# A change to a kernel

A Trainium2 kernel in raw Bass. Each change is traced through the code before it is run; then its result is given, and at the end why.

## The inputs

From the reference program:

~~~python
kernel_name = 'mk_gnn_resnorm_d2_gnn_r64_b82a0f'
~~~

The reference program's inputs, by name, type and shape:

~~~text
x: float32 [100000, 64]
src: int32 [25000]
dst: int32 [25000]
edge_type_50: int32 [25000]
L0_gnn_W1: float32 [64, 64]
L0_gnn_b1: float32 [64]
L0_gnn_W2: float32 [64, 64]
L0_gnn_b2: float32 [64]
L0_gnn_gamma: float32 [64]
L0_gnn_beta: float32 [64]
L0_gnn_eps: float32 [1]
L1_gnn_w0_rel: float32 [50, 4, 16, 16]
L1_gnn_w0_root: float32 [64, 64]
L1_gnn_b0: float32 [64]
L1_gnn_w1_rel: float32 [50, 4, 16, 16]
L1_gnn_w1_root: float32 [64, 64]
L1_gnn_b1: float32 [64]
L1_gnn_w2_rel: float32 [50, 64, 64]
L1_gnn_w2_root: float32 [64, 64]
L1_gnn_b2: float32 [64]
~~~

## The kernel

This version passes the check below. Parts that the changes do not touch are left out, as marked.

~~~python
import numpy as np
import concourse.bass as bass
from concourse import mybir
from contextlib import ExitStack
F32 = mybir.dt.float32
BF16 = mybir.dt.bfloat16
I32 = mybir.dt.int32
ALU = mybir.AluOpType
ACT = mybir.ActivationFunctionType
AX = mybir.AxisListType
N, E, D, R = 100000, 25000, 64, 50
L = 3
P = 128
T = 8
TE = -(-E // (P * T)) * T
EP = P * TE
PE_FULL = E // TE
GE = TE // T
TS = -(-(E // P + R) // T) * T
NS = P * TS
# ... lines 21 to 26 left out
W = T * D
REC = 4
WD = D + REC
BIG = 1 << 23
BINS = 10
DIGIT = 5
RADIX = 1 << DIGIT
PASSES = -(-(N - 1).bit_length() // DIGIT)
# ... lines 35 to 40 stand in the diff
def pairs(n):
    return [list(range(i, min(i + 2, n))) for i in range(0, n, 2)]
SLOT_STEPS = pairs(GS)
SUM_STEPS = pairs(GE)
STEPS = len(SLOT_STEPS) + len(SUM_STEPS)
MIXED = L * STEPS
# ... lines 47 to 53 left out
def norm_round(stage, i, us):
    return i * width(stage) + us[0][0] if stage in ("mix", "fin") else i
def norm_cols(us):
    return slice(us[0][0] * T, us[0][0] * T + T * len(us))
# ... lines 58 to 61 left out
        self.sem, self.base = {}, {}
# ... lines 63 to 68 left out
    def at(self, name, stage, count):
        return self.base[name, stage] + count
def rounds(eng, n, u, body, last=P):
# ... lines 72 to 78 left out
def build(nc, x, src, dst, etype, W1, b1, W2, b2, gamma, beta, eps, w0_rel, w0_root, b0, w1_rel,
          w1_root, c1, w2_rel, w2_root, c2, out):
    ctx = ExitStack()
    with ctx:
        def sb(name, shape, dt=F32):
            return ctx.enter_context(nc.sbuf_tensor(name, shape, dt))
        def dram(name, shape, dt=F32):
            return nc.dram_tensor(name, shape, dt, kind="Internal").ap()
        def sem(name):
            return ctx.enter_context(nc.semaphore(name))
        src_x = dram("src_x", (EP, D))
        dst_x = dram("dst_x", (EP, D))
        dst_rows = [dram(f"dst_rows{l}", (EP, D)) for l in range(L)]
# ... lines 92 to 94 left out
        node_table = dram("node_table", (N, 1))
        edge_rec = dram("edge_rec", (E, 4), I32)
# ... lines 97 to 103 stand in the diff
        pick3 = sb("pick3", [P, P], BF16)
        fold = sb("fold", [P, D])
# ... lines 106 to 108 left out
        edge1 = sb("edge1", [P, TE])
# ... lines 110 to 115 left out
        root = [sb(f"root{l}", [P, P]) for l in range(L)]
# ... lines 117 to 119 left out
        bias3 = [sb(f"bias3_{k}", [P, W], BF16) for k in range(L + 1)]
# ... lines 121 to 132 left out
        last = sb("last", [P, TE])
        openk = sb("openk", [P, TE])
        slotf = sb("slotf", [P, TE])
# ... lines 136 to 152 left out
        relt = sb("relt", [HALF, 2])
# ... lines 154 to 156 left out
        endT = sb("endT", [D, P])
        carT = sb("carT", [D, P + 1])
        carry = sb("carry", [P, D])
# ... lines 160 to 162 left out
        vr = [sb(f"vr{u}", [P, W]) for u in range(U)]
        orow = [sb(f"orow{u}", [P, W]) for u in range(U)]
        ybn = sb("ybn", [P, GD * 6])
        mom = sb("mom", [P, 2, D])
        sums = sb("sums", [P, 12])
        st = sb("st", [P, U * T, 6])
        lns = sb("lns", [P, 6, U * T])
        lnb = sb("lnb", [P, U * T])
        st2 = sb("st2", [P, U * T, 6])
        lns2 = sb("lns2", [P, 6, U * T])
        lnb2 = sb("lnb2", [P, U * T])
# ... lines 174 to 179 left out
        ring_s = [sb(f"ring_s{h}", [P, W]) for h in range(2)]
        ring_d = [sb(f"ring_d{h}", [P, W]) for h in range(2)]
# ... lines 182 to 188 stand in the diff
        inv = sb("inv", [P, TS])
# ... lines 190 to 192 left out
        bank = [ctx.enter_context(nc.psum_tensor(f"bank{k}", [P, 512], F32)) for k in range(8)]
# ... lines 194 to 204 left out
        slots_t = [(aT[2], xT[2]), (aT[3], xT[3])]
        part = [vr[2], vr[3]]
        def edge_rows(a, g, n=1):
            return a.rearrange("(p t) d -> p (t d)", p=P)[:, bass.ds(g * W, W)]
# ... lines 209 to 213 left out
        def slot_view(l, g):
            return slot_rows[l].rearrange("(p t) w -> p t w", p=P)[:, g * T:(g + 1) * T, 0:D]
# ... lines 216 to 264 left out
        S, at = SG.sem, SG.at
# ... lines 266 to 275 left out
        s_wts = sem("weights_loaded")
# ... lines 277 to 292 left out
        s_key = sem("keys_moved")
        s_std = sem("y_std")
        slot_loaded = [sem(f"slot_loaded{h}") for h in range(RING)]
        fetched = [sem(f"fetched{h}") for h in range(RING)]
        s_turned, s_copied = sem("slots_turned"), sem("slots_copied")
        msg_sums, msg_ready = sem("msg_sums"), sem("msg_ready")
# ... lines 299 to 316 stand in the diff
            return d // 2, [(d % 2, P)]
# ... lines 318 to 320 left out
        def _(dve):
            steps = [0]
            def step(ins, name=None):
                steps[0] += 1
                ins.then_inc(s_dve, 1)
                dve.wait_ge(s_dve, steps[0])
                if name:
                    DV[name] = steps[0]
            tt, ts, stt, scan = dve.tensor_tensor, dve.tensor_scalar, dve.scalar_tensor_tensor, dve.tensor_tensor_scan
# ... lines 330 to 378 left out
                dve.tensor_copy(edge_s[0:n, :, 3], dsti[0:n, :]).then_inc(s_q["step"], 1)
# ... lines 380 to 406 left out
                dve.tensor_copy(reli[0:n, :], edge_s[0:n, :, 2]).then_inc(s_q["step"], 1)
# ... lines 408 to 430 left out
            step(stt(off[:, :], off[:, :], float(P), cross[:, :], ALU.mult, ALU.add))
            step(stt(off[:, :], off[:, :], -1.0, excl[:, :], ALU.add, ALU.subtract))
# ... lines 433 to 445 stand in the diff
            ts(long_open[:, :], bank[2][0:1, P:P + 1], 1.0, None, ALU.min)
# ... lines 447 to 471 left out
            def segment_sum(use):
                dve.wait_ge(S["agg_loaded"], at("agg_loaded", use, 16))
                with dve.Fori(0, D // 4) as i:
                    for k in range(4):
# ... lines 476 to 490 stand in the diff
                        for k in range(4):
                            col = aggv[:, :, bass.ds(i * 4 + k, 1)].rearrange("p t o -> p (t o)")
                            stt(col, openk[:, :], carry[:, bass.ds(i * 4 + k, 1)], col, ALU.mult, ALU.add).then_inc(S["carried"], 1)
                with dve.If(flag < 1):
                    short = orow[2][:, 0:SHORT * D].rearrange("p (t d) -> p t d", d=D)
                    tt(short, openk[:, 0:SHORT].unsqueeze(2).to_broadcast([P, SHORT, D]),
                       carry[:, :].unsqueeze(1).to_broadcast([P, SHORT, D]), ALU.mult).then_inc(S["carried"], 1)
                    dve.wait_ge(S["carried"], at("carried", use, 1))
                    tt(aggv[:, 0:SHORT, :], aggv[:, 0:SHORT, :], short, ALU.add).then_inc(S["carried"], 1)
                    dve.sem_inc(S["carried"], D - 2)
                dve.wait_ge(S["carried"], at("carried", use, D))
# ... lines 502 to 516 left out
                    dve.tensor_copy(xT[2 * b + 1][:, :], bank[4 * b + 2][:, :]).then_inc(s_e["copied"], 1)
# ... lines 518 to 556 left out
            for h in range(2):
# ... lines 558 to 564 stand in the diff
                    for j in range(T):
                        ins = dve.bn_stats(stats_[0:p, u * T + j, :], buf[u][0:p, j * D:(j + 1) * D])
                    ins.then_inc(S[seen], 1)
                c = lambda k: at(inner, stage, r * 4 + k)
                dve.wait_ge(S[seen], nth(seen, stage, i, us[-1][0]))
                me, m2e, mo, m2o = (stats_[:, q, k] for k in (1, 2, 4, 5))
                tt(small[:, 0, q], me, mo, ALU.add)
                tt(small[:, 1, q], me, mo, ALU.subtract)
                tt(small[:, 2, q], m2e, m2o, ALU.add).then_inc(S[inner], 1)
                dve.wait_ge(S[inner], c(1))
# ... lines 575 to 580 stand in the diff
                stt(nb[:, q], small[:, 0, q], -0.5, small[:, 5, q], ALU.mult, ALU.mult).then_inc(S[inner], 1)
                dve.wait_ge(S[inner], c(4))
                for u, p in us:
                    for j in range(T):
                        k = u * T + j
                        ins = ts(buf[u][0:p, j * D:(j + 1) * D], buf[u][0:p, j * D:(j + 1) * D], small[0:p, 5, k:k + 1],
                                 nb[0:p, k:k + 1], ALU.mult, ALU.add)
                    ins.then_inc(S[final], 1)
            LN1 = ("v_stats", "ln_step", "var_ready", "std_ready", "x1_ready")
            LN2 = ("v2_stats", "ln2_step", "var2_ready", "std2_ready", "out_ready")
            def sum_x(stage, i, us):
                for u, p in us:
                    if stage in FIRST:
                        dve.wait_ge(S["v2_ready"], free("v2_ready", stage, i, u))
                    else:
                        dve.wait_ge(S[f"stored{u}"], at(f"stored{u}", stage, 16 * (i + 1)))
                    dve.wait_ge(S["y_ready"], nth("y_ready", stage, i, u))
                    stt(vr[u][0:p, :], bank[2 * u][0:p, :], 0.0, xr[u][0:p, :], ALU.max, ALU.add).then_inc(S["v_ready"], 1)
                dve.wait_ge(S["v_ready"], nth_after_free("v_ready", stage, i, us[-1][0]))
# ... lines 600 to 603 left out
            def x1d(i, us):
                for u, p in us:
# ... lines 606 to 608 left out
                    stt(orow[u][:, :], xr[u][:, :], eps1[:, 0:1], agg_group(g), ALU.mult, ALU.add).then_inc(S["x0_ready"], 1)
# ... lines 610 to 613 left out
                dve.wait_ge(S[f"stored{u}"], at(f"stored{u}", "x1d", 16 + 16 * uses("x1d", u)))
# ... lines 615 to 621 stand in the diff
                    dve.wait_ge(S[sm], at(sm, stage, 16 * (i + 1)))
# ... lines 623 to 628 stand in the diff
                dense_out("dense", i, us)
            rounds(dve, DENSE_ONLY, U, dense, last=REST)
# ... lines 631 to 667 left out
            step(ins)
# ... lines 669 to 689 stand in the diff
                    row = slice(t * D, (t + 1) * D)
                    n = a * T + t
                    if t or g:
                        prev = sums[:, (t - 1) * D:t * D] if t else part[(a - 1) % 2][:, (T - 1) * D:T * D]
                        dve.wait_ge(joined, n)
                        ins = stt(sums[:, row], prev, keep[:, g * T + t:g * T + t + 1], rows[:, row], ALU.mult, ALU.add)
                    else:
# ... lines 697 to 733 stand in the diff
                    dve.wait_ge(S[f"scattered{u}"], at(f"scattered{u}", "fin", 16 + 16 * T * i))
                    dve.wait_ge(S[f"x1_loaded{u}"], at(f"x1_loaded{u}", "fin", 16 * (i + 1)))
                    tt(vr[u][:, :], agg[:, g * W:(g + 1) * W], aT[u][:, :], ALU.add).then_inc(S["v_final"], 1)
# ... lines 737 to 740 left out
        def _(sp):
# ... lines 742 to 767 left out
            for h in range(2):
                q = slice(h * D, (h + 1) * D)
                for tile, w in ((w1, W1), (w2, W2), (root[0], w0_root), (root[1], w1_root), (root[2], w2_root)):
                    sp.dma_start(tile[q, q], w[:, :]).then_inc(s_wts, 16)
                for tile, b in ((b1c, b1), (rootb[0], b0), (rootb[1], c1), (rootb[2], c2)):
                    sp.dma_start(tile[q, :], b.rearrange("(d o) -> d o", o=1)).then_inc(s_wts, 16)
# ... lines 774 to 787 stand in the diff
            with sp.Fori(0, GS) as g:
# ... lines 789 to 871 left out
            def load_slots(l, j):
                n = slot_no_of(l, j)
                if n >= RING:
                    sp.wait_ge(s_turned, n - RING + 1)
                if l:
                    m = slot_no_of(l - 1, j)
                    sp.wait_ge(base_out[m % 2], 16 * nth_use(m, 2))
# ... lines 879 to 885 stand in the diff
                    i, us = dense_at(d)
                    load_nodes("mix", i, us)
            def store_dense(d):
                if d >= 0:
                    i, us = dense_at(d)
# ... lines 891 to 896 stand in the diff
            sp.wait_ge(S["v_ready"], at("v_ready", "mix", U))
            load_dense(0)
            sp.wait_ge(s_dve, DV["slots_ready"])
            sp.dma_start(agg[:, :], dst_rows[0].rearrange("(p t) d -> p (t d)", p=P)).then_inc(dst_in, 16)
# ... lines 901 to 927 stand in the diff
                for u, _ in us:
                    if i:
                        sp.wait_ge(S["v_final"], at("v_final", "fin", U + (i - 1) * U + u + 1))
                    sp.dma_start(aT[u][:, :], edge_rows(dst_rows[0], i * U + u)).then_inc(S[f"x1_loaded{u}"], 16)
            rounds(sp, GE, U, load_x1)
        @block.gpsimd
        def _(pool):
# ... lines 935 to 938 left out
            for t_, v_ in ((srci, 0), (dsti, N), (reli, R), (dprev, -1)):
                pool.memset(t_[:, :], v_)
# ... lines 941 to 946 stand in the diff
            pool.iota(bins[:, :], [[1, R]], base=0, channel_multiplier=0, allow_small_or_imprecise_dtypes=True)
# ... lines 948 to 973 left out
                        pool.tensor_copy(ring_q[0:PE_FULL, :, :], edge_s[0:PE_FULL, bass.ds(g * T, T), :]).then_inc(s_q["copied"], 1)
# ... lines 975 to 1072 left out
            for u in range(U):
                pool.wait_ge(S[f"stored{u}"], at(f"stored{u}", "x1d", 16 + 16 * per_buffer(GE, U, u)))
# ... lines 1075 to 1080 stand in the diff
                    pool.wait_ge(slot_loaded[b], 16 * nth_use(n, RING))
                    for k in range(T):
                        pool.indirect_dma_start(
                            out=wide_flat[b][:, k * D:(k + 1) * D], out_offset=None, in_=dst_rows[l][:, :],
                            in_offset=bass.IndirectOffsetOnAxis(ap=lidx[:, j * T + k:j * T + k + 1], axis=0),
                            bounds_check=EP - 1, oob_is_err=False).then_inc(fetched[b], 16)
                for h in range(2):
                    pool.wait_ge(msg_out[h], 16 * per_buffer(slot_no_of(l + 1, 0), 2, h))
                for g in range(GE):
# ... lines 1090 to 1093 left out
                    for k in range(T):
                        pool.indirect_dma_start(
                            out=gath[b][:, k * D:(k + 1) * D], out_offset=None, in_=msg_rows[:, :],
                            in_offset=bass.IndirectOffsetOnAxis(ap=addr_i[:, g * T + k:g * T + k + 1], axis=0),
# ... lines 1098 to 1116 left out
        def _(act):
# ... lines 1118 to 1172 left out
            def dense(i, us):
# ... lines 1174 to 1179 left out
                for u, p in us:
                    act.wait_ge(S["out_ready"], nth("out_ready", "dense", i, u))
                    act.dma_start(node_rows(out, FIRST["dense"] + i * U + u, p), orow[u][0:p, :]).then_inc(S[f"stored{u}"], 16)
# ... lines 1183 to 1212 stand in the diff
                    u = us[0][0]
                    act.wait_ge(S["r0_ready"], nth("r0_ready", "mix", i, u))
                    act.activation(aT[u][:, :], bank[2 * u][:, :], ACT.Relu, bias=rootb[0][:, 0:1]).then_inc(S["r0_relu"], 1)
            def r1_relu(d):
                if d >= 0:
                    i, us = dense_at(d)
                    u = us[0][0]
                    act.wait_ge(S["r1_ready"], nth("r1_ready", "mix", i, u))
                    act.activation(xT[u][:, :], bank[2 * u + 1][:, :], ACT.Relu, bias=rootb[1][:, 0:1]).then_inc(S["r1_relu"], 1)
            def second_copy(d):
                if d >= 0:
                    copy_x1("mix", *dense_at(d))
            def second_std(d):
                if d >= 0:
                    root_std("mix", "var2_ready", "std2_ready", *dense_at(d), 1)
# ... lines 1228 to 1272 stand in the diff
            rounds(act, GE, U, final)
        @block.tensor
        def _(pe):
            mm = pe.matmul
            pe.sem_inc(S["x_turned"], U)
            step = [0]
            def done(ins):
# ... lines 1280 to 1296 left out
            pe.wait_ge(s_dve, DV["tile_rel"])
# ... lines 1298 to 1303 left out
            def turn(dest, rows, p):
                for j in range(4):
                    ins = pe.transpose(dest[:, j * p:(j + 1) * p], rows[0:p, j * P:(j + 1) * P], ident[0:p, 0:p])
                return ins
# ... lines 1308 to 1325 left out
            def rows_out(dest, lhs, w, bias, p):
                if bias is not None:
                    mm(dest[0:p, :], pick3[:, 0:p], bias[:, :], start=True, stop=False, skip_group_check=True)
                for j in range(4):
                    ins = mm(dest[0:p, j * P:(j + 1) * P], lhs[:, j * p:(j + 1) * p], w[:, :], start=bias is None,
                             stop=True, skip_group_check=True)
                return ins
            def stats(i, us):
                turn_x("stats", i, us)
                hidden("stats", i, us)
                for u, p in us:
                    pe.wait_ge(S["hid_relu"], at("hid_relu", "stats", i * U + u + 1))
# ... lines 1338 to 1350 stand in the diff
                    g = i * 2 + b
# ... lines 1352 to 1354 left out
                    turn(bank[4 * b + 2], xr[2 * b + 1], P).then_inc(s_e["turned"], 1)
# ... lines 1356 to 1434 left out
            def turn_slots(l, j):
# ... lines 1436 to 1485 stand in the diff
            def second_root(root_k, d):
# ... lines 1487 to 1536 stand in the diff
def kernel(**inputs):
# ... lines 1538 to 1549 left out
~~~

## The check

Each version is built for the chip and then run in the instruction-level simulator with its race detector on. The run must end, and the outputs must be finite and agree with the reference within bounds. A version can fail by a data race, a semaphore race, a deadlock, NaN or inf, wrong values, a read of memory that it has not written, or a refusal by the build. The simulator fills memory that was never written with NaN and refuses most reads of bytes that still belong to an earlier tile.

## Change 1, to the kernel above

~~~diff
--- before.py
+++ after.py
@@ -35,6 +35,8 @@
 HALF = TS // 2
 EPS = 1e-5
 SHORT = T
+HT = T // 2
+HW = HT * D
 SORTING = 3
 FASTER = 2 * SORTING
 RING = 4
@@ -97,7 +99,7 @@
         key_line = dram("key_line", (NS + 1,))
         agg = sb("agg", [P, TE * D])
         aggv = agg[:, :].rearrange("p (t d) -> p t d", d=D)
-        rel_w = sb("rel_w", [D, L * R * D])
+        rel_w = sb("rel_w", [D + 1, R * 2 * D])
         ident = sb("ident", [P, P])
         before = sb("before", [P, P])
         ones = sb("ones", [P, P])
@@ -182,7 +184,10 @@
         wide_flat = [sb(f"wide{h}", [P, T * WD]) for h in range(RING)]
         wide = [w[:, :].rearrange("p (t w) -> p t w", w=WD) for w in wide_flat]
         gath = [sb(f"gath{h}", [P, W]) for h in range(RING)]
-        dst_t = sb("dst_t", [P, W])
+        dst_t = [sb(f"dst_t{h}", [P, W]) for h in range(2)]
+        opened = sb("opened", [P, D])
+        open_f = sb("open_f", [P, 2])
+        open_pos = sb("open_pos", [P, 1], I32)
         idx_a = [sb(f"idx_a{h}", [P, T], I32) for h in range(U)]
         idx_b = [sb(f"idx_b{h}", [P, T], I32) for h in range(2)]
         val = [sb(f"val{h}", [P, T]) for h in range(U)]
@@ -299,18 +304,22 @@
         msg_out = [sem(f"msg_out{h}") for h in range(2)]
         base_ready, base_relu = sem("base_ready"), sem("base_relu")
         base_out = [sem(f"base_out{h}") for h in range(2)]
-        pre_turned, pre_copied, pre_rows, pre_done = (sem("pre_" + k) for k in ("turned", "copied", "rows", "done"))
+        pre_turned, pre_copied, pre_rows = (sem("pre_" + k) for k in ("turned", "copied", "rows"))
+        next_w = sem("next_weights")
+        open_got, open_fixed, open_put = sem("open_got"), sem("open_fixed"), sem("open_put")
         got = [sem(f"msgs_got{h}") for h in range(RING)]
         joined, added = sem("rows_joined"), sem("chunk_added")
         dst_in, dst_out = sem("dst_rows_in"), sem("dst_rows_out")
-        relu_v, relu_a = sem("dst_relu_vector"), sem("dst_relu_scalar")
         RADIX_STEPS = 2 + 2 * RADIX // 8 + 3 + 1 + 6 + 5 * RADIX // 8 - 1 + 2
         DV = {}
-        WTS = 16 * 34
+        WTS = 16 * 31
+        NEXT_W = (0, 6, 7)
         def slot_no_of(l, j):
             return l * GS + j
         def chunk_of(l, g):
             return l * GE + g
+        def dst_bank(g, k):
+            return bank[4 + 2 * (g % 2) + k]
         def nth_use(n, ring):
             return n // ring + 1
         def dense_at(d):
@@ -433,13 +442,18 @@
             for h in range(2):
                 step(ts(relge[:, :], tend[0:HALF, :], tile_no[:, h:h + 1], None, ALU.is_le))
                 step(dve.tensor_reduce(relt[:, h:h + 1], relge[:, :], AX.X, ALU.add))
-            step(ts(relt[:, :], relt[:, :], float(R - 1), float(D), ALU.min, ALU.mult), "tile_rel")
+            step(ts(relt[:, :], relt[:, :], float(R - 1), float(2 * D), ALU.min, ALU.mult), "tile_rel")
             place(step, relf, R, BINS)
             step(ts(tmpf[:, :], relf[:, :], float(R), float(BIG), ALU.is_ge, ALU.mult))
             step(tt(hi_i[:, :], slotf[:, :], tmpf[:, :], ALU.add))
             step(ts(lo_i[:, :], hi_i[:, :], P - 1, None, ALU.bitwise_and))
             step(ts(hi_i[:, :], hi_i[:, :], 7, None, ALU.logical_shift_right))
             step(stt(addr_i[:, :], lo_i[:, :], float(TS), hi_i[:, :], ALU.mult, ALU.add))
+            step(tt(slotf[:, :], last[:, :], openk[:, :], ALU.mult))
+            step(tt(slotf[:, :], slotf[:, :], edge1[:, :], ALU.mult))
+            step(dve.tensor_reduce(open_f[:, 0:1], slotf[:, :], AX.X, ALU.add))
+            step(ts(open_f[:, 1:2], open_f[:, 0:1], 0.0, float(BIG), ALU.is_equal, ALU.mult))
+            step(stt(open_pos[:, :], open_f[:, 0:1], -1.0, open_f[:, 1:2], ALU.add, ALU.add))
             dve.wait_ge(s_pe, 4)
             dve.tensor_copy(akT[:, :], bank[2][0:D, 0:P])
             dve.memset(carT[:, 0:1], 0.0)
@@ -476,15 +490,17 @@
                         col = aggv[:, :, bass.ds(i * 4 + k, 1)].rearrange("p t o -> p (t o)")
                         scan(col, keep[:, :], col, 0.0, ALU.mult, ALU.add).then_inc(S["scanned"], 1)
                 dve.wait_ge(S["scanned"], at("scanned", use, D))
-                carry_over(use)
-            def carry_over(use):
+                carry_rows(use, 4)
+                add_carry(use)
+            def carry_rows(use, turn):
                 dve.wait_ge(S["end_turned"], at("end_turned", use, 1))
-                dve.tensor_copy(endT[:, :], bank[4][0:D, 0:P]).then_inc(S["carry_step"], 1)
+                dve.tensor_copy(endT[:, :], bank[turn][0:D, 0:P]).then_inc(S["carry_step"], 1)
                 dve.wait_ge(S["carry_step"], at("carry_step", use, 1))
                 scan(carT[:, 1:P + 1], akT[:, :], endT[:, :], 0.0, ALU.mult, ALU.add).then_inc(S["carry_step"], 1)
                 dve.wait_ge(S["carry_turned"], at("carry_turned", use, 1))
-                dve.tensor_copy(carry[:, :], bank[5][:, 0:D]).then_inc(S["carry_step"], 1)
+                dve.tensor_copy(carry[:, :], bank[turn + 1][:, 0:D]).then_inc(S["carry_step"], 1)
                 dve.wait_ge(S["carry_step"], at("carry_step", use, 3))
+            def add_carry(use):
                 flag = dve.value_load(long_open[0:1, 0:1], min_val=0, max_val=1)
                 with dve.If(flag > 0):
                     with dve.Fori(0, D // 4) as i:
@@ -558,7 +574,10 @@
                 q = slice(h * D, (h + 1) * D)
                 ins = stt(w2n[:, q], w2[:, q], 0.5, mom[:, 1, :], ALU.mult, ALU.mult)
             step(ins, "w2n")
-            def layer_norm(stage, i, us, buf, stats_, small, nb, names):
+            def layer_norm(*a):
+                norm_stats(*a)
+                norm_rows(*a)
+            def norm_stats(stage, i, us, buf, stats_, small, nb, names):
                 seen, inner, var, std, final = names
                 q, r = norm_cols(us), norm_round(stage, i, us)
                 for u, p in us:
@@ -575,6 +594,10 @@
                 stt(small[:, 1, q], small[:, 1, q], D / 4.0, small[:, 1, q], ALU.mult, ALU.mult).then_inc(S[inner], 1)
                 dve.wait_ge(S[inner], c(2))
                 tt(small[:, 3, q], small[:, 1, q], small[:, 2, q], ALU.add).then_inc(S[var], 1)
+            def norm_rows(stage, i, us, buf, stats_, small, nb, names):
+                seen, inner, var, std, final = names
+                q, r = norm_cols(us), norm_round(stage, i, us)
+                c = lambda k: at(inner, stage, r * 4 + k)
                 dve.wait_ge(S[std], at(std, stage, r + 1))
                 dve.reciprocal(small[:, 5, q], small[:, 4, q]).then_inc(S[inner], 1)
                 dve.wait_ge(S[inner], c(3))
@@ -615,7 +638,7 @@
             def dense_x1(stage, i, us):
                 sum_x(stage, i, us)
                 layer_norm(stage, i, us, vr, st, lns, lnb, LN1)
-            def dense_out(stage, i, us):
+            def dense_sum(stage, i, us):
                 for u, p in us:
                     sm = f"stored{u}" if stage == "dense" else f"out_stored{u}"
                     dve.wait_ge(S["r2_ready"], nth("r2_ready", stage, i, u))
@@ -623,6 +646,8 @@
                     dve.wait_ge(S["x1_ready"], nth("x1_ready", stage, i, u))
                     tt(orow[u][0:p, :], bank[2 * u][0:p, :], vr[u][0:p, :], ALU.add).then_inc(S["v2_ready"], 1)
                 dve.wait_ge(S["v2_ready"], nth_after_free("v2_ready", stage, i, us[-1][0]))
+            def dense_out(stage, i, us):
+                dense_sum(stage, i, us)
                 layer_norm(stage, i, us, orow, st2, lns2, lnb2, LN2)
             def dense(i, us):
                 dense_x1("dense", i, us)
@@ -669,21 +694,25 @@
             step(tt(runX, runX, runS, ALU.subtract))
             step(dve.reciprocal(runX, runX), "run_inv")
             dve.wait_ge(s_pe, 9)
+            for pair in slots_t:
+                for t_ in pair:
+                    dve.memset(t_[D:D + 1, :], 1.0)
             step(dve.tensor_copy(inv[:, :], bank[4][:, 0:TS]), "slots_ready")
             for u in range(2):
                 dve.wait_ge(S[f"stored{u}"], at(f"stored{u}", "dense", 16 + 16 * uses("dense", u)))
             def mean(l, j):
                 n = slot_no_of(l, j)
-                h = n % 2
-                dve.wait_ge(msg_sums, n + 1)
-                if n >= 2:
-                    dve.wait_ge(msg_out[h], 16 * nth_use(n - 2, 2))
-                tt(ring_d[h][:, :].rearrange("p (t d) -> p t d", d=D),
-                   bank[6][:, :].rearrange("p (t d) -> p t d", d=D),
-                   inv[:, j * T:(j + 1) * T].unsqueeze(2).to_broadcast([P, T, D]), ALU.mult).then_inc(msg_ready, 1)
+                for h in range(2):
+                    dve.wait_ge(msg_sums, 2 * n + h + 1)
+                    if n >= 2 and not h:
+                        dve.wait_ge(msg_out[n % 2], 16 * nth_use(n - 2, 2))
+                    tt(ring_d[n % 2][:, h * HW:(h + 1) * HW].rearrange("p (t d) -> p t d", d=D),
+                       bank[6 + h][:, :].rearrange("p (t w) -> p t w", w=2 * D)[:, :, 0:D],
+                       inv[:, j * T + h * HT:j * T + (h + 1) * HT].unsqueeze(2).to_broadcast([P, HT, D]),
+                       ALU.mult).then_inc(msg_ready, 1)
             def sum_chunk(l, g):
                 a = chunk_of(l, g)
-                b, cols = a % RING, slice(g * T, (g + 1) * T)
+                b = a % RING
                 rows, sums = gath[b], part[a % 2]
                 dve.wait_ge(got[b], 16 * T * nth_use(a, RING))
                 for t in range(T):
@@ -697,37 +726,54 @@
                         ins = dve.tensor_copy(sums[:, row], rows[:, row])
                     ins.then_inc(joined, 1)
                 dve.wait_ge(joined, (a + 1) * T)
-                dve.wait_ge(pre_done, a + 1)
-                tt(agg[:, g * W:(g + 1) * W], agg[:, g * W:(g + 1) * W], sums[:, :], ALU.add).then_inc(added, 1)
-            def first_dense(d):
+                dve.wait_ge(pre_rows, a + 1)
+                tt(agg[:, g * W:(g + 1) * W], dst_bank(g, 1)[:, :], sums[:, :], ALU.add).then_inc(added, 1)
+            def first_sum(d):
                 i, us = dense_at(d)
-                dense_x1("mix", i, us)
-            def second_dense(d):
+                sum_x("mix", i, us)
+                norm_stats("mix", i, us, vr, st, lns, lnb, LN1)
+            def first_rows(d):
+                i, us = dense_at(d)
+                norm_rows("mix", i, us, vr, st, lns, lnb, LN1)
+            def second_sum(d):
                 if d >= 0:
                     i, us = dense_at(d)
-                    dense_out("mix", i, us)
+                    dense_sum("mix", i, us)
+                    norm_stats("mix", i, us, orow, st2, lns2, lnb2, LN2)
+            def second_rows(d):
+                if d >= 0:
+                    i, us = dense_at(d)
+                    norm_rows("mix", i, us, orow, st2, lns2, lnb2, LN2)
             for l in range(L):
                 for s, group in enumerate(SLOT_STEPS):
                     d = l * STEPS + s
+                    second_rows(d - 2)
                     mean(l, group[0])
-                    first_dense(d)
+                    first_sum(d)
                     if len(group) > 1:
                         mean(l, group[1])
-                    second_dense(d - 1)
+                    first_rows(d)
+                    second_sum(d - 1)
                 for s, group in enumerate(SUM_STEPS):
                     d = l * STEPS + len(SLOT_STEPS) + s
+                    second_rows(d - 2)
                     sum_chunk(l, group[0])
-                    first_dense(d)
+                    if len(group) == 1:
+                        carry_rows(f"m{l}", 6)
+                        if l < L - 1:
+                            dve.wait_ge(open_got, 16 * (l + 1))
+                            tt(opened[:, :], opened[:, :], carry[:, :], ALU.add).then_inc(open_fixed, 1)
+                    first_sum(d)
                     if len(group) > 1:
                         sum_chunk(l, group[1])
-                    second_dense(d - 1)
-                if l == L - 1:
-                    second_dense(MIXED - 1)
-                dve.wait_ge(added, chunk_of(l, GE))
-                carry_over(f"m{l}")
+                    first_rows(d)
+                    second_sum(d - 1)
                 if l < L - 1:
-                    for g in range(0, GE, 2):
-                        ts(agg[:, g * W:(g + 1) * W], agg[:, g * W:(g + 1) * W], 0.0, None, ALU.max).then_inc(relu_v, 1)
+                    dve.wait_ge(dst_out, 16 * GE * (l + 1))
+                add_carry(f"m{l}")
+            second_rows(MIXED - 2)
+            second_sum(MIXED - 1)
+            second_rows(MIXED - 1)
             def final(i, us):
                 for u, p in us:
                     g = i * U + u
@@ -774,14 +820,17 @@
             for k, b in enumerate((b2, gamma, beta, b0, c1, c2)):
                 sp.dma_start(row_v[:, k, :], b.partition_broadcast(P)).then_inc(s_wts, 16)
             sp.dma_start(eps1[:, :], eps.partition_broadcast(P)).then_inc(s_wts, 16)
-            wv = rel_w[:, :].rearrange("d (l r o) -> d l r o", l=L, r=R)
-            nb = w0_rel.shape[1]
-            db = D // nb
-            for l, w in ((0, w0_rel), (1, w1_rel)):
-                for b in range(nb):
-                    q = slice(b * db, (b + 1) * db)
-                    sp.dma_start(wv[q, l, :, q], w[:, b].rearrange("r d o -> d r o")).then_inc(s_wts, 16)
-            sp.dma_start(wv[:, 2], w2_rel.rearrange("r d o -> d r o")).then_inc(s_wts, 16)
+            wv = rel_w[:, :].rearrange("d (r o) -> d r o", r=R)
+            def blocks(w, w_root, b, done):
+                nb = w.shape[1]
+                db = D // nb
+                for k in range(nb):
+                    q = slice(k * db, (k + 1) * db)
+                    sp.dma_start(wv[q, :, q], w[:, k].rearrange("r d o -> d r o")).then_inc(done, 16)
+                sp.dma_start(wv[0:D, :, D:2 * D], w_root[:, :].unsqueeze(1).to_broadcast([D, R, D])).then_inc(done, 16)
+                sp.dma_start(wv[D:D + 1, :, D:2 * D],
+                             b.rearrange("(o d) -> o d", o=1).unsqueeze(1).to_broadcast([1, R, D])).then_inc(done, 16)
+            blocks(w0_rel, w0_root, b0, s_wts)
             sp.wait_ge(s_fill, 2)
             sp.dma_start(node_table.rearrange("(p t) o -> p (t o)", p=PE_FULL), zeros[0:PE_FULL, :]).then_inc(s_zero, 16)
             sp.dma_start(key_line[0:1].rearrange("(p o) -> p o", p=1), zeros[0:1, 0:1]).then_inc(s_zero, 16)
@@ -879,7 +928,7 @@
                 sp.dma_start(slot_tile(n % RING), slot_view(l, j)).then_inc(slot_loaded[n % RING], 16)
             def store_messages(l, j):
                 n = slot_no_of(l, j)
-                sp.wait_ge(msg_ready, n + 1)
+                sp.wait_ge(msg_ready, 2 * n + 2)
                 sp.dma_start(edge_rows(msg_rows, j), ring_d[n % 2][:, :]).then_inc(msg_out[n % 2], 16)
             def load_dense(d):
                 if d < MIXED:
@@ -891,6 +940,10 @@
                     u = us[0][0]
                     sp.wait_ge(S["out_ready"], nth("out_ready", "mix", i, u))
                     sp.dma_start(node_rows(out, d, P), orow[u][:, :]).then_inc(S[f"out_stored{u}"], 16)
+            def store_chunk(l, g):
+                if l < L - 1:
+                    sp.wait_ge(added, chunk_of(l, g) + 1)
+                    sp.dma_start(edge_rows(dst_rows[l + 1], g), agg[:, g * W:(g + 1) * W]).then_inc(dst_out, 16)
             for j in range(RING):
                 load_slots(0, j)
             shift_keys()
@@ -901,27 +954,29 @@
             for l in range(L):
                 for s, group in enumerate(SLOT_STEPS):
                     d = l * STEPS + s
-                    load_dense(d + 1)
-                    store_dense(d - 2)
                     for j in group:
                         if j + RING < GS:
                             load_slots(l, j + RING)
+                        if j == group[0]:
+                            load_dense(d + 1)
+                            store_dense(d - 3)
                         store_messages(l, j)
                 for s, group in enumerate(SUM_STEPS):
                     d = l * STEPS + len(SLOT_STEPS) + s
+                    if s == 0:
+                        sp.wait_ge(msg_sums, 2 * slot_no_of(l + 1, 0))
+                        if l == 0:
+                            blocks(w1_rel, w1_root, c1, next_w)
+                        elif l == 1:
+                            sp.dma_start(wv[0:D, :, 0:D], w2_rel.rearrange("r d o -> d r o")).then_inc(next_w, 16)
                     load_dense(d + 1)
-                    store_dense(d - 2)
+                    store_dense(d - 3)
                     if s == 1 and l < L - 1:
                         for j in range(RING):
                             load_slots(l + 1, j)
-                if l < L - 1:
-                    for g in range(GE):
-                        if g % 2:
-                            sp.wait_ge(relu_a, l * (GE // 2) + g // 2 + 1)
-                        else:
-                            sp.wait_ge(relu_v, l * (GE - GE // 2) + g // 2 + 1)
-                        sp.dma_start(edge_rows(dst_rows[l + 1], g), agg[:, g * W:(g + 1) * W]).then_inc(dst_out, 16)
-            sp.wait_ge(msg_sums, slot_no_of(L, 0))
+                    for g in group:
+                        store_chunk(l, g)
+            store_dense(MIXED - 3)
             store_dense(MIXED - 2)
             store_dense(MIXED - 1)
             def load_x1(i, us):
@@ -941,6 +996,7 @@
             pool.memset(dnext[:, :], N).then_inc(s_fill, 1)
             for b in range(RING):
                 pool.memset(gath[b][:, :], 0.0)
+            pool.memset(opened[:, :], 0.0)
             pool.memset(zeros[:, :], 0.0).then_inc(s_fill, 1)
             for k, sm in enumerate(s_tab + s_ws + [S[f"scattered{u}"] for u in range(U)]):
                 pool.dma_start(primer[:, k:k + 1], eps.rearrange("(p o) -> p o", p=1)).then_inc(sm, 16)
@@ -1075,6 +1131,15 @@
             for l in range(L):
                 if l:
                     pool.wait_ge(dst_out, 16 * GE * l)
+                    pool.indirect_dma_start(
+                        out=opened[:, :], out_offset=None, in_=dst_rows[l][:, :],
+                        in_offset=bass.IndirectOffsetOnAxis(ap=open_pos[:, 0:1], axis=0),
+                        bounds_check=EP - 1, oob_is_err=False).then_inc(open_got, 16)
+                    pool.wait_ge(open_fixed, l)
+                    pool.indirect_dma_start(
+                        out=dst_rows[l][:, :], out_offset=bass.IndirectOffsetOnAxis(ap=open_pos[:, 0:1], axis=0),
+                        in_=opened[:, :], in_offset=None, bounds_check=EP - 1, oob_is_err=False).then_inc(open_put, 16)
+                    pool.wait_ge(open_put, 16 * l)
                 for j in range(GS):
                     n = slot_no_of(l, j)
                     b = n % RING
@@ -1183,30 +1248,32 @@
             rounds(act, DENSE_ONLY, U, dense, last=REST)
             def copy_slots(l, j):
                 n = slot_no_of(l, j)
+                f = ACT.Relu if l else ACT.Copy
                 act.wait_ge(s_turned, n + 1)
-                act.activation(slots_t[n % 2][0][0:D, :], bank[4][0:D, :], ACT.Copy)
-                act.activation(slots_t[n % 2][1][0:D, :], bank[4][D:P, :], ACT.Copy).then_inc(s_copied, 1)
+                if n >= 2:
+                    act.wait_ge(msg_sums, 2 * (n - 1))
+                act.activation(slots_t[n % 2][0][0:D, :], bank[4 + n % 2][0:D, :], f)
+                act.activation(slots_t[n % 2][1][0:D, :], bank[4 + n % 2][D:P, :], f).then_inc(s_copied, 1)
             def next_rows(l, j):
                 if l == L - 1:
                     return
                 n = slot_no_of(l, j)
-                h = n % 2
-                act.wait_ge(base_ready, n + 1)
-                if n >= 2:
-                    act.wait_ge(base_out[h], 16 * nth_use(n - 2, 2))
-                act.activation(ring_s[h][:, :], bank[7][:, :], ACT.Relu).then_inc(base_relu, 1)
-                act.wait_ge(base_relu, n + 1)
-                act.dma_start(slot_view(l + 1, j), ring_s[h][:, :].rearrange("p (t d) -> p t d", d=D)).then_inc(base_out[h], 16)
+                b = n % 2
+                for h in range(2):
+                    act.wait_ge(msg_ready, 2 * n + h + 1)
+                    if n >= 2 and not h:
+                        act.wait_ge(base_out[b], 16 * nth_use(n - 2, 2))
+                    act.activation(ring_s[b][:, h * HW:(h + 1) * HW].rearrange("p (t d) -> p t d", d=D),
+                                   bank[6 + h][:, :].rearrange("p (t w) -> p t w", w=2 * D)[:, :, D:2 * D],
+                                   ACT.Relu).then_inc(base_relu, 1)
+                act.wait_ge(base_relu, 2 * n + 2)
+                act.dma_start(slot_view(l + 1, j), ring_s[b][:, :].rearrange("p (t d) -> p t d", d=D)).then_inc(base_out[b], 16)
             def copy_dst(l, g):
                 a = chunk_of(l, g)
                 act.wait_ge(pre_turned, a + 1)
-                act.activation(dst_t[:, :], bank[5][:, :], ACT.Copy).then_inc(pre_copied, 1)
-            def keep_dst(l, g):
-                a = chunk_of(l, g)
-                act.wait_ge(pre_rows, a + 1)
-                if l:
-                    act.wait_ge(dst_out, 16 * GE * l)
-                act.activation(agg[:, g * W:(g + 1) * W], bank[5][:, :], ACT.Copy).then_inc(pre_done, 1)
+                if a >= 2:
+                    act.wait_ge(pre_rows, a - 1)
+                act.activation(dst_t[a % 2][:, :], dst_bank(g, 0)[:, :], ACT.Relu if l else ACT.Copy).then_inc(pre_copied, 1)
             def r0_relu(d):
                 if d >= 0:
                     i, us = dense_at(d)
@@ -1228,45 +1295,36 @@
             for l in range(L):
                 for s, group in enumerate(SLOT_STEPS):
                     d = l * STEPS + s
-                    own = [g for g in group if g < GE]
+                    copy_slots(l, group[0])
                     copy_x("mix", *dense_at(d))
+                    second_std(d - 2)
                     second_copy(d - 1)
-                    copy_slots(l, group[0])
-                    if own:
-                        copy_dst(l, own[0])
                     relu_hidden("mix", *dense_at(d), eps1[:, 0:1])
                     r0_relu(d - 1)
                     next_rows(l, group[0])
-                    if own:
-                        keep_dst(l, own[0])
+                    if len(group) > 1:
+                        copy_slots(l, group[1])
                     r1_relu(d - 1)
                     root_std("mix", "var_ready", "std_ready", *dense_at(d), 0)
                     if len(group) > 1:
-                        copy_slots(l, group[1])
-                        if len(own) > 1:
-                            copy_dst(l, own[1])
                         next_rows(l, group[1])
-                        if len(own) > 1:
-                            keep_dst(l, own[1])
-                    second_std(d - 1)
                 for s, group in enumerate(SUM_STEPS):
                     d = l * STEPS + len(SLOT_STEPS) + s
+                    copy_dst(l, group[0])
                     copy_x("mix", *dense_at(d))
+                    second_std(d - 2)
                     second_copy(d - 1)
                     relu_hidden("mix", *dense_at(d), eps1[:, 0:1])
                     r0_relu(d - 1)
+                    if len(group) > 1:
+                        copy_dst(l, group[1])
                     r1_relu(d - 1)
                     root_std("mix", "var_ready", "std_ready", *dense_at(d), 0)
-                    second_std(d - 1)
-                if l == L - 1:
-                    second_copy(MIXED - 1)
-                    r0_relu(MIXED - 1)
-                    r1_relu(MIXED - 1)
-                    second_std(MIXED - 1)
-                else:
-                    act.wait_ge(S["carried"], at("carried", f"m{l}", D))
-                    for g in range(1, GE, 2):
-                        act.activation(agg[:, g * W:(g + 1) * W], agg[:, g * W:(g + 1) * W], ACT.Relu).then_inc(relu_a, 1)
+            second_std(MIXED - 2)
+            second_copy(MIXED - 1)
+            r0_relu(MIXED - 1)
+            r1_relu(MIXED - 1)
+            second_std(MIXED - 1)
             def final(i, us):
                 for u, p in us:
                     root_std("fin", "var_ready", "std_ready", i, [(u, p)], 1)
@@ -1338,13 +1396,13 @@
                     mm(bank[2 * u][:, 0:4 * p], w2[:, :], aT[u][:, 0:4 * p], start=True, stop=True).then_inc(S["y_ready"], 1)
             rounds(pe, GD, U, stats, last=REST)
             pe.wait_ge(S["y_counted"], at("y_counted", "stats", GD + U))
-            def carry_turns(use, end):
-                pe.transpose(bank[4][0:D, 0:P], end, ident[:, :]).then_inc(S["end_turned"], 1)
+            def carry_turns(use, end, b):
+                pe.transpose(bank[b][0:D, 0:P], end, ident[:, :]).then_inc(S["end_turned"], 1)
                 pe.wait_ge(S["carry_step"], at("carry_step", use, 2))
-                pe.transpose(bank[5][:, 0:D], carT[:, 0:P], ident[0:D, 0:D]).then_inc(S["carry_turned"], 1)
+                pe.transpose(bank[b + 1][:, 0:D], carT[:, 0:P], ident[0:D, 0:D]).then_inc(S["carry_turned"], 1)
                 pe.wait_ge(S["carry_step"], at("carry_step", use, 3))
             pe.wait_ge(S["scanned"], at("scanned", "neigh", D))
-            carry_turns("neigh", agg[:, (TE - 1) * D:TE * D])
+            carry_turns("neigh", agg[:, (TE - 1) * D:TE * D], 4)
             pe.sem_inc(s_e["turned"], 2)
             def edge_change(i, us):
                 for b, _ in us:
@@ -1436,50 +1494,47 @@
                 n = slot_no_of(l, j)
                 b = n % RING
                 pe.wait_ge(fetched[b], 16 * T * nth_use(n, RING))
-                if n:
-                    pe.wait_ge(s_copied, n)
+                if n >= 2:
+                    pe.wait_ge(s_copied, n - 1)
+                if l and j < 2:
+                    pe.wait_ge(added, chunk_of(l, 0))
                 for k in range(0, T, 2):
-                    ins = pe.transpose(bank[4][:, k * D:(k + 2) * D], wide_flat[b][:, k * D:(k + 2) * D], ident[:, :])
+                    ins = pe.transpose(bank[4 + n % 2][:, k * D:(k + 2) * D], wide_flat[b][:, k * D:(k + 2) * D], ident[:, :])
                 ins.then_inc(s_turned, 1)
             def weight_columns(j):
                 return [pe.value_load(rel_tab[0:1, j * T + k:j * T + k + 1]) for k in range(T)]
-            def slot_lhs(n, k):
-                return slots_t[n % 2][k % 2][0:D, (k // 2) * P:(k // 2 + 1) * P]
-            def messages(l, j, w_at):
+            def slot_products(l, j, w_at):
                 n = slot_no_of(l, j)
                 pe.wait_ge(s_copied, n + 1)
-                if n:
-                    pe.wait_ge(msg_ready, n)
-                for k in range(T):
-                    ins = mm(bank[6][:, k * D:(k + 1) * D], slot_lhs(n, k),
-                             rel_w[:, bass.ds(w_at[k] + l * R * D, D)], start=True, stop=True)
-                ins.then_inc(msg_sums, 1)
-            def next_rows(l, j):
-                if l == L - 1:
-                    return
-                n = slot_no_of(l, j)
-                if n:
-                    pe.wait_ge(base_relu, n)
-                mm(bank[7][:, :], pick3[:, :], bias3[1 + l][:, :], start=True, stop=False, skip_group_check=True)
-                for k in range(T):
-                    ins = mm(bank[7][:, k * D:(k + 1) * D], slot_lhs(n, k), root[l][0:D, 0:D], start=False, stop=True,
-                             skip_group_check=True)
-                ins.then_inc(base_ready, 1)
+                for h in range(2):
+                    if n:
+                        pe.wait_ge(msg_ready, 2 * n - 1 + h)
+                        if l < L - 1 or j == 0:
+                            pe.wait_ge(base_relu, 2 * n - 1 + h)
+                    for k in range(h * HT, (h + 1) * HT):
+                        ins = mm(bank[6 + h][:, (k % HT) * 2 * D:(k % HT + 1) * 2 * D],
+                                 slots_t[n % 2][k % 2][0:D + 1, (k // 2) * P:(k // 2 + 1) * P],
+                                 rel_w[0:D + 1, bass.ds(w_at[k], 2 * D)], start=True, stop=True)
+                    ins.then_inc(msg_sums, 1)
             def turn_dst(l, g):
                 a = chunk_of(l, g)
                 if l == 0:
                     pe.wait_ge(dst_in, 16)
-                elif g % 2:
-                    pe.wait_ge(relu_a, (l - 1) * (GE // 2) + g // 2 + 1)
                 else:
-                    pe.wait_ge(relu_v, (l - 1) * (GE - GE // 2) + g // 2 + 1)
-                if a:
-                    pe.wait_ge(pre_done, a)
-                turn(bank[5], agg[:, g * W:(g + 1) * W], P).then_inc(pre_turned, 1)
+                    pe.wait_ge(S["carried"], at("carried", f"m{l - 1}", D))
+                if g < 2:
+                    pe.wait_ge(s_copied, slot_no_of(l + 1, 0))
+                    pe.wait_ge(msg_ready, 2 * slot_no_of(l + 1, 0))
+                    pe.wait_ge(base_relu, 2 * slot_no_of(min(l + 1, L - 1), 0))
+                else:
+                    pe.wait_ge(pre_copied, a - 1)
+                turn(dst_bank(g, 0), agg[:, g * W:(g + 1) * W], P).then_inc(pre_turned, 1)
             def dst_root(l, g):
                 a = chunk_of(l, g)
                 pe.wait_ge(pre_copied, a + 1)
-                rows_out(bank[5], dst_t, root[l], bias3[1 + l], P).then_inc(pre_rows, 1)
+                if g >= 2:
+                    pe.wait_ge(added, a - 1)
+                rows_out(dst_bank(g, 1), dst_t[a % 2], root[l], bias3[1 + l], P).then_inc(pre_rows, 1)
             def second_turn(d):
                 if d >= 0:
                     turn_x1("mix", *dense_at(d))
@@ -1487,50 +1542,46 @@
                 if d >= 0:
                     root_k("mix", *dense_at(d))
             for l in range(L):
+                if l:
+                    pe.wait_ge(next_w, 16 * NEXT_W[l])
                 for s, group in enumerate(SLOT_STEPS):
                     d = l * STEPS + s
-                    own = [g for g in group if g < GE]
                     w_at = weight_columns(group[0])
+                    turn_slots(l, group[0])
                     turn_x("mix", *dense_at(d))
                     second_turn(d - 1)
-                    turn_slots(l, group[0])
-                    if own:
-                        turn_dst(l, own[0])
+                    slot_products(l, group[0], w_at)
                     hidden("mix", *dense_at(d))
                     second_root(root_0, d - 1)
-                    messages(l, group[0], w_at)
-                    next_rows(l, group[0])
-                    if own:
-                        dst_root(l, own[0])
+                    if len(group) > 1:
+                        w_at = weight_columns(group[1])
+                        turn_slots(l, group[1])
                     dense_y("mix", *dense_at(d))
                     second_root(root_1, d - 1)
                     if len(group) > 1:
-                        w_at = weight_columns(group[1])
-                        turn_slots(l, group[1])
-                        if len(own) > 1:
-                            turn_dst(l, own[1])
+                        slot_products(l, group[1], w_at)
                     second_root(root_2, d - 1)
-                    if len(group) > 1:
-                        messages(l, group[1], w_at)
-                        next_rows(l, group[1])
-                        if len(own) > 1:
-                            dst_root(l, own[1])
                 for s, group in enumerate(SUM_STEPS):
                     d = l * STEPS + len(SLOT_STEPS) + s
+                    turn_dst(l, group[0])
                     turn_x("mix", *dense_at(d))
                     second_turn(d - 1)
+                    dst_root(l, group[0])
                     hidden("mix", *dense_at(d))
                     second_root(root_0, d - 1)
+                    if len(group) > 1:
+                        turn_dst(l, group[1])
                     dense_y("mix", *dense_at(d))
                     second_root(root_1, d - 1)
+                    if len(group) > 1:
+                        dst_root(l, group[1])
                     second_root(root_2, d - 1)
-                if l == L - 1:
-                    second_turn(MIXED - 1)
-                    second_root(root_0, MIXED - 1)
-                    second_root(root_1, MIXED - 1)
-                    second_root(root_2, MIXED - 1)
-                pe.wait_ge(joined, chunk_of(l, GE) * T)
-                carry_turns(f"m{l}", part[(chunk_of(l, GE) - 1) % 2][:, (T - 1) * D:T * D])
+                pe.wait_ge(joined, chunk_of(l + 1, 0) * T)
+                carry_turns(f"m{l}", part[(chunk_of(l, GE) - 1) % 2][:, (T - 1) * D:T * D], 6)
+            second_turn(MIXED - 1)
+            second_root(root_0, MIXED - 1)
+            second_root(root_1, MIXED - 1)
+            second_root(root_2, MIXED - 1)
 _INS = ['x', 'src', 'dst', 'edge_type_50', 'L0_gnn_W1', 'L0_gnn_b1', 'L0_gnn_W2', 'L0_gnn_b2', 'L0_gnn_gamma',
         'L0_gnn_beta', 'L0_gnn_eps', 'L1_gnn_w0_rel', 'L1_gnn_w0_root', 'L1_gnn_b0', 'L1_gnn_w1_rel',
         'L1_gnn_w1_root', 'L1_gnn_b1', 'L1_gnn_w2_rel', 'L1_gnn_w2_root', 'L1_gnn_b2']
~~~

### Trace

1. The diff in order.
 - Constants HT=4, HW=256.
 - `rel_w` becomes [65, 6400]; `dst_t` doubles; `opened`, `open_f`, `open_pos` are new.
 - Semaphores `pre_done`, `relu_v`, `relu_a` go; `next_w`, `open_got`, `open_fixed`, `open_put` come. WTS becomes 16*31.
 - `tile_rel` scales by 128; five DVE steps build `open_pos`.
 - `carry_over` splits, and the mix carries move to banks 6 and 7.
 - `layer_norm` and `dense_out` split; `second_rows` runs two steps late.
 - A ones row is written at partition 64 of `slots_t`.
 - `mean` works in halves on banks 6 and 7; `sum_chunk` reads `dst_bank(g, 1)`.
 - SP stores chunks early and reloads weights per layer.
 - Pool patches open rows in DRAM.
 - ACT and PE are reordered; slot turns alternate banks 4 and 5.

2. Numbers: TE=200, GE=25, TS=248, GS=31, 16 slot steps, 13 sum steps, STEPS=29, MIXED=87. SBUF shrinks: `rel_w` drops from 38400 to 25600 bytes, while `dst_t` adds 2048 and `opened` 256.

3. Does WTS agree? `NEXT_W` 6 means nb+2=6, so nb=4 for w1. With nb=4 for w0 too, the old nine loads become six and 34-9+6=31. Layer 1 waits 96, layer 2 waits 112. The seventh DMA goes out only after `msg_sums` reaches 124, so it cannot help meet 96.

4. Are weights overwritten while in use? SP waits `2 * slot_no_of(l + 1, 0)`, 62 for layer 0, which covers every product. Layer 1's diagonal blocks land where layer 0's did. Row 64, columns 0:64 of each relation need zero; that fill is in a left-out line, and its form cannot be checked. Offsets reach 49*128=6272, plus 128 gives 6400, inside the tile.

5. Who writes row 64 of `slots_t`? DVE memsets `t_[D:D+1, :]` before the `slots_ready` copy, which reads bank 4. PE's first slot turn overwrites bank 4, so whatever orders that read before the turn also orders the memsets; that wait is in left-out lines. ACT later writes only 0:D, and mix dense uses u=0,1, so aT[2], aT[3], xT[2], xT[3] keep the ones. Start partition 64 with K=65 gives matching operands.

6. Banks 6 and 7 in slots: four products of 128 columns fill 512 exactly. For n=5, PE waits `msg_ready` 9 then 10, the two halves of slot 4, and the same for `base_relu`. ACT waits `msg_ready` 2n+h+1, so its read follows DVE's, and PE waits both. The Trainium skill says simultaneous engine accesses to one bank and quadrant collide, reads included; these are chained. At l=2, j=0 the `base_relu` waits are 123 and 124, the total. Later slots need only DVE.

7. Banks 4 and 5: turn n waits `s_copied` n-1, so n-2 is copied out. ACT overwrites `slots_t[n % 2]` after `msg_sums` 2(n-1). Into sums: `turn_dst(l, 0)` waits all copies, all means and `base_relu` 62, 124, 124. Chunk g≥2 waits `pre_copied` a-1 for the turned bank and `added` a-1 for the product bank. `dst_t[a % 2]` waits `pre_rows` a-1. Out of sums: slot 31 enters bank 5, which chunk 24 used for its result; `added` 25 covers it. Bank 4 was released by `pre_copied`.

8. Carry on banks 6 and 7: chunk 23 last used them. `joined` for chunk 24 follows `added` for chunk 23 in DVE order, and PE's final `carry_step` wait protects the next slot product.

9. Can the last sum step deadlock? DVE stops in `carry_rows` before `first_sum(d)`. PE must first finish `hidden(d)`, `dense_y(d)` and the roots of d-1. ACT supplies copy_x(d), second_std(d-2), second_copy(d-1), relu_hidden(d), r0 and r1 before it reaches root_std(d), the first item needing `first_sum(d)`. x1 of d-1 is ready from the previous step. So PE arrives.
 - `open_got` then needs all 25 stores: SP waits out_ready of d-3 (done) and `added` of chunk 24 (done before `carry_rows`). Pool then gathers. No cycle.

10. Ordinary slot step: DVE begins with second_rows(d-2), whose statistics came in step d-1; ACT reaches second_std(d-2) after one slot copy and copy_x. PE's second product waits `base_relu` of the first, which ACT issues before `copy_slots(group[1])`. SP issues store_dense(d-3) before messages, and second_sum(d-1) needs exactly that slot of `orow` freed. At the end d=84, 85, 86 are stored, normalised and given std in order.

11. Is the early store right in value? Rows go out without carry and without relu. The position is the sum of last*openk*edge1, minus 1. One open leading run per partition has at most one last edge. With none, index 8388607 exceeds EP-1 and is skipped. Every prefix row that is not last stays unpatched; the printed use of `last` suggests gathers address only last rows, though `lidx` is built in left-out lines. Relu moves to `copy_slots` and `copy_dst`, and repeating it on already clipped base rows changes nothing. `slotf` is reused after its printed final reader.

12. Ordering of the patch: gather at `dst_out` 400, DVE adds `carry`, `open_fixed` 1, scatter, `open_put` 16, then fetches. The Trainium skill asks for the full completion count before a dependent DMA, and each wait is full. `opened` is memset, so skipped partitions are finite. For l=0 and l=1, DVE alters `agg` in `add_carry` only after `dst_out` 400(l+1); PE turns it after `carried`.

13. Removed wait: SP's `msg_sums` before `load_x1` overwrites aT[2]. The l=2, s=0 wait for 186 precedes it and covers all products. The relu semaphores' readers are gone as well.

14. Norm counters: stats add two and rows add two to `inner`; first norms run d then d, second norms run rows(d-2) before stats(d-1), so r*4+k still holds. First and second norms use separate buffers.

15. No fault follows from printed lines. The riskiest access is PE's read of the ones row and of the zero part of `rel_w` row 64; the memsets before `slots_ready` close the first, and the second rests on a left-out fill. The forecast is a pass, with remaining doubt in left-out uses of `slotf` and `lidx`.

Verdict before the run: it passes the check (chance of passing: 77 in 100).

### Result

The version passed the check. It also gave the right result on a Trainium2 chip.

## Why change 1 passed

A near version failed with a data race:

~~~text
PsumBankConflict: PSUM bank conflict (core 0): Activation READ(bank6) and the earlier DVE READ(bank6) both use PSUM bank 6, partitions 0-31, and nothing orders them: the earlier instruction is DVE instruction #2036 and engine Activation is only synchronized with DVE instructions through #2035.
Prior Instruction I-3232 : DVE TensorTensor wait:S[msg_sums]>=1 out=[dt.float32@ring_d0_set:[[512, 128], [1, 256]]] in=[dt.float32@bank6_set:[[512, 128], [128, 4], [1, 64]], dt.float32@inv_set:[[248, 128], [1, 4], [0, 64]]] op=AluOpType.mult  update:S[msg_ready]++1
[cut]
~~~

From that version to this one:

~~~diff
--- before.py
+++ after.py
@@ -1261,5 +1261,5 @@
                 b = n % 2
                 for h in range(2):
-                    act.wait_ge(msg_sums, 2 * n + h + 1)
+                    act.wait_ge(msg_ready, 2 * n + h + 1)
                     if n >= 2 and not h:
                         act.wait_ge(base_out[b], 16 * nth_use(n - 2, 2))
~~~

The easiest place to break is the shared message bank. `slot_products` now writes both results of a product into `bank[6 + h]`: columns 0:D for `mean`, D:2*D for `next_rows`. DVE and ScalarE therefore each read one bank over the same partitions. Before the change `mean` read bank 6 and `next_rows` read bank 7, so separate banks protected them.

The deciding rule is on the PSUM page of the Trainium skill: two engines on one bank and quadrant at once collide, reads against reads and disjoint columns included. The message enforces the same rule.

`act.wait_ge(msg_ready, 2 * n + h + 1)` keeps it right, because `mean` increments `msg_ready` once per half after its bank read. In the near version that line waited on `msg_sums`, the same PE count that DVE waits for. For slot 0, half 0, both engines were released at 1. The message names exactly this: a DVE read of bank6 with wait `msg_sums` >= 1, an Activation read of bank6, and Activation synchronized one DVE instruction short, at #2035 instead of #2036.

PE closes the other side by waiting for `msg_ready` at `2 * n - 1 + h` before rewriting a half, and for `base_relu` at the same count wherever ScalarE read the previous slot (`l < L - 1 or j == 0`).

The trace in hindsight. The forecast was right. Step 6 decided it: ACT's wait on `msg_ready` puts its read after DVE's, with read against read recognised as a collision. Its values hold: 9 and 10 for n=5, 123 and 124 for n=62. One statement is false, in step 5: "Start partition 64 with K=65". Both matmul operands are sliced `0:D + 1`, so they start at partition 0; it is the memset of the ones row that starts at 64. The zero fill of `rel_w` row 64 (step 4), the wait before the first turn (step 5) and the uses of `lidx` and `slotf` (step 11) rested on left-out lines. The passing check and the correct chip result settle those value doubts for the tested inputs. The trace named no fault.

To carry over. When a change packs results read by two engines into one PSUM bank and quadrant, check that the second reader waits on the first reader's completion, not merely on the matmul that feeds both, and that the next write waits for both.
